# Expert-phase record loading: token records are transposed by DMA on the way from DRAM, replacing the tensor-engine transposes and the vector-engine copies

A Trainium2 kernel in raw Bass, reviewed for correctness before it was run.

## The reference

~~~python
import numpy as np
import jax
import jax.numpy as jnp
def _softmax(x, axis=-1):
    return jax.nn.softmax(x, axis=axis)
def _gelu(x):
    return jax.nn.gelu(x, approximate=True)
def _silu(x):
    return jax.nn.silu(x)
def _sigmoid(x):
    return jax.nn.sigmoid(x)
def _layernorm(x, axis=-1, eps=1e-05):
    m = jnp.mean(x, axis=axis, keepdims=True)
    v = jnp.var(x, axis=axis, keepdims=True)
    return (x - m) / jnp.sqrt(v + eps)
def _scatter_add(tgt, idx, src, axis=0):
    return tgt.at[idx].add(src)
def _segment_sum(src, seg, n):
    return jax.ops.segment_sum(src, seg, n)
kernel_name = 'mk_xattn_ffn_d1_seqx_r4_355d5a'
def setup_inputs(seed: int=0):
    np.random.seed(seed)
    _w = jnp.asarray
    def _rec_inputs():
        import jax
        import jax.numpy as jnp
        _rk = jax.random.key(seed)
        x = -0.0002928 + 1 * jax.random.normal(jax.random.fold_in(_rk, 1), (32, 128, 256), jnp.float32)
        _lenS = 128 - jax.random.randint(jax.random.fold_in(_rk, 7), (32,), 0, max(1, 128 // 4) + 1, jnp.int32)
        _lenS2 = 128 - jax.random.randint(jax.random.fold_in(_rk, 8), (32,), 0, max(1, 128 // 4) + 1, jnp.int32)
        _ctx_1024P = jax.random.normal(jax.random.fold_in(_rk, 11), (32, 16, 256), jnp.float32)
        _ctx_1024c = jax.random.dirichlet(jax.random.fold_in(_rk, 511), 0.3 * jnp.ones((16,), jnp.float32), (32, 128))
        _ctx_1024t = jnp.einsum('bsk,bkd->bsd', _ctx_1024c, _ctx_1024P)
        _ctx_1024t = _ctx_1024t * jax.lax.rsqrt(jnp.mean(jnp.square(_ctx_1024t)) + 1e-12) * 0.953939
        ctx_1024 = -1.39393e-06 + 0.999914 * (_ctx_1024t + 0.3 * jax.random.normal(jax.random.fold_in(_rk, 611), (32, 128, 256), jnp.float32))
        return (x, ctx_1024)
    x, ctx_1024 = _rec_inputs()
    def _L0_xattn_setup():
        import jax, jax.numpy as jnp
        import numpy as np
        N_HEADS = 16
        D_MODEL = 256
        D_K = D_MODEL // N_HEADS
        B, T = (2, 512)
        key = jax.random.key(seed)
        ks = jax.random.split(key, 12)
        s = 1.0 / np.sqrt(D_MODEL)
        inp = {'q': jax.random.normal(ks[0], (B, T, D_MODEL), jnp.float32), 'k': jax.random.normal(ks[1], (B, T, D_MODEL), jnp.float32), 'v': jax.random.normal(ks[2], (B, T, D_MODEL), jnp.float32), 'Wq': jax.random.normal(ks[3], (D_MODEL, D_MODEL), jnp.float32) * s, 'bq': jax.random.normal(ks[4], (D_MODEL,), jnp.float32) * s, 'Wk': jax.random.normal(ks[5], (D_MODEL, D_MODEL), jnp.float32) * s, 'bk': jax.random.normal(ks[6], (D_MODEL,), jnp.float32) * s, 'Wv': jax.random.normal(ks[7], (D_MODEL, D_MODEL), jnp.float32) * s, 'bv': jax.random.normal(ks[8], (D_MODEL,), jnp.float32) * s, 'Wo': jax.random.normal(ks[9], (D_MODEL, D_MODEL), jnp.float32) * s, 'bo': jax.random.normal(ks[10], (D_MODEL,), jnp.float32) * s, 'alpha': jnp.ones((1, N_HEADS, 1, 1), jnp.float32) * 10.0}
        return inp
    _L0_xattn_all = _L0_xattn_setup()
    _L0_xattn_in = {k: v for k, v in _L0_xattn_all.items() if k in ('Wq', 'bq', 'Wk', 'bk', 'Wv', 'bv', 'Wo', 'bo', 'alpha')}
    del _L0_xattn_all
    def _L0_ffn_setup():
        import jax, jax.numpy as jnp
        import numpy as np
        B, T, D, H, E, K = (2, 1024, 256, 1024, 8, 2)
        key = jax.random.key(seed)
        ks = jax.random.split(key, 5)
        scale = 0.02
        x = jax.random.normal(ks[0], (B, T, D), dtype=jnp.float32)
        Wr = jax.random.normal(ks[1], (D, E), dtype=jnp.float32) * scale
        W1 = jax.random.normal(ks[2], (E, D, H), dtype=jnp.float32) * scale
        b1 = jnp.zeros((E, H), dtype=jnp.float32)
        W2 = jax.random.normal(ks[3], (E, H, D), dtype=jnp.float32) * scale
        b2 = jnp.zeros((E, D), dtype=jnp.float32)
        return {'x': x, 'Wr': Wr, 'W1': W1, 'b1': b1, 'W2': W2, 'b2': b2}
    _L0_ffn_all = _L0_ffn_setup()
    _L0_ffn_in = {k: v for k, v in _L0_ffn_all.items() if k in ('Wr', 'W1', 'b1', 'W2', 'b2')}
    del _L0_ffn_all
    return {'x': x, 'ctx_1024': ctx_1024, 'L0_xattn_Wq': _L0_xattn_in['Wq'], 'L0_xattn_bq': _L0_xattn_in['bq'], 'L0_xattn_Wk': _L0_xattn_in['Wk'], 'L0_xattn_bk': _L0_xattn_in['bk'], 'L0_xattn_Wv': _L0_xattn_in['Wv'], 'L0_xattn_bv': _L0_xattn_in['bv'], 'L0_xattn_Wo': _L0_xattn_in['Wo'], 'L0_xattn_bo': _L0_xattn_in['bo'], 'L0_xattn_alpha': _L0_xattn_in['alpha'], 'L0_ffn_Wr': _L0_ffn_in['Wr'], 'L0_ffn_W1': _L0_ffn_in['W1'], 'L0_ffn_b1': _L0_ffn_in['b1'], 'L0_ffn_W2': _L0_ffn_in['W2'], 'L0_ffn_b2': _L0_ffn_in['b2']}
def reference(x, ctx_1024, L0_xattn_Wq, L0_xattn_bq, L0_xattn_Wk, L0_xattn_bk, L0_xattn_Wv, L0_xattn_bv, L0_xattn_Wo, L0_xattn_bo, L0_xattn_alpha, L0_ffn_Wr, L0_ffn_W1, L0_ffn_b1, L0_ffn_W2, L0_ffn_b2):
    import jax
    import jax.numpy as jnp
    def _L0_xattn_ref(q, k, v, Wq, bq, Wk, bk, Wv, bv, Wo, bo, alpha):
        import jax, jax.numpy as jnp
        import numpy as np
        N_HEADS = 16
        D_MODEL = 256
        D_K = D_MODEL // N_HEADS
        B, T = (2, 512)
        Bsz, Tlen, _ = q.shape
        def proj(x, W, b):
            y = x @ W + b
            return y.reshape(Bsz, Tlen, N_HEADS, D_K).transpose(0, 2, 1, 3)
        qh = proj(q, Wq, bq)
        kh = proj(k, Wk, bk)
        vh = proj(v, Wv, bv)
        scores = jnp.einsum('bhqd,bhkd->bhqk', qh, kh)
        norm_q = jnp.linalg.norm(qh, axis=-1)
        norm_k = jnp.linalg.norm(kh, axis=-1)
        D_udps = (norm_q[..., :, None] + norm_k[..., None, :]) ** 2
        D_safe = jnp.where(D_udps == 0.0, jnp.inf, D_udps)
        scores = alpha * 4.0 * scores / D_safe
        attn = jax.nn.softmax(scores, axis=-1)
        out = jnp.einsum('bhqk,bhkd->bhqd', attn, vh)
        out = out.transpose(0, 2, 1, 3).reshape(Bsz, Tlen, D_MODEL)
        return out @ Wo + bo
    def _L0_ffn_ref(x, Wr, W1, b1, W2, b2):
        import jax, jax.numpy as jnp
        import numpy as np
        B, T, D, H, E, K = (2, 1024, 256, 1024, 8, 2)
        logits = jnp.einsum('btd,de->bte', x, Wr)
        probs = jax.nn.softmax(logits, axis=-1)
        w, idx = jax.lax.top_k(probs, K)
        w = w / jnp.sum(w, axis=-1, keepdims=True)
        dispatch = jnp.sum(jax.nn.one_hot(idx, E, dtype=x.dtype) * w[..., None], axis=-2)
        h = jax.nn.gelu(jnp.einsum('btd,edh->ebth', x, W1) + b1[:, None, None, :], approximate=False)
        y = jnp.einsum('ebth,ehd->ebtd', h, W2) + b2[:, None, None, :]
        out = jnp.einsum('ebtd,bte->btd', y, dispatch)
        return out
    x = x + _L0_xattn_ref(_layernorm(x, axis=-1), ctx_1024, ctx_1024, L0_xattn_Wq, L0_xattn_bq, L0_xattn_Wk, L0_xattn_bk, L0_xattn_Wv, L0_xattn_bv, L0_xattn_Wo, L0_xattn_bo, L0_xattn_alpha)
    x = x + _L0_ffn_ref(_layernorm(x, axis=-1), L0_ffn_Wr, L0_ffn_W1, L0_ffn_b1, L0_ffn_W2, L0_ffn_b2)
    return x
_drawn_inputs = setup_inputs
def setup_inputs(seed=0):
    import zlib
    import numpy as np
    out = dict(_drawn_inputs(seed))
    spreads = {'L0_xattn_alpha': (10.0, 0.2), 'L0_ffn_b1': (0.0, 0.362), 'L0_ffn_b2': (0.0, 0.1)}
    factors = {'L0_xattn_bk': 3.395}
    for name, (base, spread) in spreads.items():
        noise = np.random.default_rng([zlib.crc32(name.encode()), seed]).standard_normal(out[name].shape)
        drawn = base * np.exp(spread * noise) if base else spread * noise
        out[name] = jnp.asarray(drawn.astype(out[name].dtype))
    for name, factor in factors.items():
        out[name] = (out[name] * factor).astype(out[name].dtype)
    return out
~~~

## The kernel before

This version passed the check below.

Parts that the change does not touch are left out, as marked.

~~~python
import itertools
from contextlib import ExitStack
import numpy as np
import concourse.bass as bass
from concourse import mybir
F32, BF16, F16, I32 = mybir.dt.float32, mybir.dt.bfloat16, mybir.dt.float16, mybir.dt.int32
ALU, ACT, AX = mybir.AluOpType, mybir.ActivationFunctionType, mybir.AxisListType
P = 128
NB, D, NH, DK = 32, 256, 16, 16
NP = NB // 2
T = NB * P
DC = D // P
NE, H = 8, 1024
HC = H // P
EPS = 1e-5
TWO = 1
SLOT = TWO * P
NSLOT = 2 * T // SLOT + NE - 1
SOON = 20
SOON_PAIR = 11
REGION = T + SLOT
REC = D + NE + 1
NSPLIT = 3
STRIP = 32
RROWS = NSPLIT * STRIP
VC = 32
X_SCALE = 2.0 ** 11
QK_SCALE = 2.0 ** 12
ONE = 1 << 23
LN2 = float(np.log(2.0))
CHAINS = {
    "dve_norms": ["mant", "ah", "parts", "coef"],
    "dve_route": ["rd", "racc", "rtok", "rpos", "ridx"],
    "dve_split": ["wdg", "wss", "wcl", "wsc"],
# ... lines 35 to 49 left out
PLACE = {event: (chain, i, len(events)) for chain, events in CHAINS.items() for i, event in enumerate(events)}
TURNS = [
# ... lines 52 to 60 left out
LATE_BANK = {"wo0": 0, "ob1": 2, "oc1": 0, "wo1": 2, "xu0": 0, "lg0": 0, "xu1": 0, "lg1": 0, "rank": 0}
def build(nc, ctx, io):
    (x, c, wq, bq, wk, bk, wv, bv, wo, bo, alpha, wr, w1, b1, w2, b2, out) = io
    sems = {}
    def sig(event):
        name = PLACE[event][0] if event in PLACE else event
        if name not in sems:
            sems[name] = ctx.enter_context(nc.semaphore(name))
# ... lines 69 to 71 left out
        return sig(event), (count - 1) * m + i + 1
    def dma(event, count):
        return sig(event), 16 * count
    turns = [(what, it + d, freed, (it + d) // 2 + 1 if what == "rank" else it + d + 1 if b is None else 2 * (it + d) + b + 1)
             for it in range(-2, NP + 3) for what, d, freed, b in TURNS
             if 0 <= it + d < NP and (what != "rank" or (it + d) % 2) and (it + d < NP - 1 or what not in LATE_BANK)]
    turns += [("wo0", NP - 1, "x10", NP), ("ob1", NP - 1, "on", 2 * NP), ("oc1", NP - 1, "ote", 2 * NP),
              ("wo1", NP - 1, "x11", NP), ("xu0", NP - 1, "xue", 2 * NP - 1), ("lg0", NP - 1, "rl_0", NP),
              ("xu1", NP - 1, "xue", 2 * NP), ("lg1", NP - 1, "rl_1", NP), ("rank", NP - 1, "rpos", NP // 2)]
    bank_of = [LATE_BANK[what] if p == NP - 1 and what in LATE_BANK else i % 3 for i, (what, p, _, _) in enumerate(turns)]
    place = {(what, p): i for i, (what, p, _, _) in enumerate(turns)}
    xrec_d = nc.dram_tensor("xrec", [NE * REGION + SLOT, REC], I32).ap()
    w2s_d = nc.dram_tensor("w2s", [NE, P, 2 * HC * D], F16).ap()
    def alloc(stack, name, shape, dt):
        return stack.enter_context(nc.sbuf_tensor(name, shape, dt))
    def bank(name, shape, dt):
        return ctx.enter_context(nc.psum_tensor(name, shape, dt))
    w1s = alloc(ctx, "w1s", [P, NE, 2, DC, H], F16)
    id16 = alloc(ctx, "id16", [P, P], F16)
    ones_f = alloc(ctx, "ones_f", [P, P], F32)
    k1 = alloc(ctx, "k1", [P, NE], I32)
    k2 = alloc(ctx, "k2", [P, NE], I32)
    kb = alloc(ctx, "kb", [P, NE], I32)
    b1t = alloc(ctx, "b1t", [P, NE, HC], F32)
    acc_cnt = alloc(ctx, "acc_cnt", [P, NE], BF16)
    ebase = alloc(ctx, "ebase", [P, 4, NE], F32)
    cnt_f = alloc(ctx, "cnt_f", [P, NE], F32)
    ones_b = alloc(ctx, "ones_b", [P, P], BF16)
    tiles_i = alloc(ctx, "tiles_i", [P, NE], I32)
    tiles = alloc(ctx, "tiles", [P, NE], F32)
    ends = alloc(ctx, "ends", [P, NE], F32)
    unit = alloc(ctx, "unit_row", [P, NE], F32)
    slot_n = alloc(ctx, "slot_n", [1, NSLOT, NE], I32)
    past = alloc(ctx, "past", [1, NSLOT, NE], F32)
    n_past = alloc(ctx, "n_past", [1, NSLOT], F32)
    start = alloc(ctx, "start", [1, NSLOT], F32)
    rowf = alloc(ctx, "rowf", [1, NSLOT], F32)
    slot_e = alloc(ctx, "slot_e", [1, NSLOT], I32)
    slot_row = alloc(ctx, "slot_row", [1, NSLOT], I32)
    mk = alloc(ctx, "mk", [P, NE], I32)
    hsc = alloc(ctx, "hsc", [P, NE], I32)
    inv1 = alloc(ctx, "inv1", [P, NE], I32)
    inv2 = alloc(ctx, "inv2", [P, NE], I32)
    cnt_i = alloc(ctx, "cnt_i", [P, NE], I32)
    s_ps = bank("s_ps", [P, 2, 512], F32)
    u_ps = bank("u_ps", [P, 1024], F32)
    pv_ps = bank("pv_ps", [P, 512], F32)
    gen = [bank(f"gen{i}", [P, 512], F32) for i in range(3)]
    def turn(what, p):
        return gen[bank_of[place[what, p]]]
    def bank_free(bank, end):
        i = max(i for i in range(end) if bank_of[i] == bank)
        return at(turns[i][2], turns[i][3])
    def pe_turn(pe, what, p):
        i = place[what, p]
        if bank_of[i] in bank_of[:i]:
            pe.wait_ge(*bank_free(bank_of[i], i))
        return turn(what, p)
    wo_sb = alloc(ctx, "wo_sb", [P, DC, D], F32)
# ... lines 131 to 161 left out
    with ExitStack() as a:
# ... lines 163 to 212 left out
        norm_bufs["lm"] = lm_bufs
        def weight_tile(which, ex, part):
            if which == 1:
                return w1s[:, ex:ex + 1, part, :, :].rearrange("p o k h -> p (o k h)")
# ... lines 217 to 225 left out
        def sync_program(sp):
            def load(b, p):
                row = (2 * p + b) * P
                if p:
                    sp.wait_ge(*at(f"xn{b}", p))
                sp.dma_start(xin[b][:, :], x[row:row + P, :]).then_inc(sig(f"ldx{b}"), 16)
                if p >= 2:
                    sp.wait_ge(*at(f"v{b}", p - 1))
                sp.dma_start(cin[b][:, p % 2, :, :].rearrange("q k t -> q (k t)"), c[row:row + P, :]).then_inc(sig(f"ldc{b}_{p % 2}"), 16)
            def residual(b, p):
                if p:
                    sp.wait_ge(*at(f"x1{b}", p))
                row = (2 * p + b) * P
                sp.dma_start(xres[b][:, :], x[row:row + P, :]).then_inc(sig(f"ldr{b}"), 16)
            def load_weights(p):
                if p:
# ... lines 242 to 244 left out
                else:
                    src = w2[p - NE:p - NE + 1, :, :].rearrange("o (k q) h -> q (o k) h", q=P)
                sp.dma_start(wl[:, :].rearrange("q (k h) -> q k h", k=DC if p < NE else HC), src).then_inc(sig("ldw"), 16)
            def store_x1(b, p):
                sp.wait_ge(*at(f"x1{b}", p + 1))
                row = (2 * p + b) * P
                sp.dma_start(out[row:row + P, :], x1[b][:, :]).then_inc(sig(f"stx{b}"), 16)
            def flat_rows(p):
                for b in range(2):
# ... lines 254 to 274 left out
            for it in range(-2, NP + 2):
# ... lines 276 to 292 left out
                if it == -2:
                    sp.wait_ge(*at("set_pool", 4))
                    for i in range(TWO):
                        row = NE * REGION + i * P
                        sp.dma_start(xrec_d[row:row + P, :], padrec[:, :]).then_inc(sig("set_pad"), 16)
                    sp.wait_ge(*at("set_dve", 2))
                    sp.dma_start(out[T:T + P, :], zrow[:, :]).then_inc(sig("set_pad"), 16)
            def load_records(s):
                j = s % U
                if s >= U:
                    sp.wait_ge(*dma(f"add{j}", s // U))
                row = sp.value_load(slot_row[0:1, s:s + 1], min_val=0, max_val=NE * REGION)
                sp.dma_start(rb[j][:, :], xrec_d[bass.ds(row, SLOT), :]).then_inc(sig(f"ldrec{j}"), 16)
            def load_w2(e):
                sp.dma_start(w2s[:, e, :, :, :].rearrange("q s k d -> q (s k d)"), w2s_d[e, :, :]).then_inc(sig(f"ldw2_{e}"), 16)
            sp.wait_ge(*at("soon", 1))
            sp.wait_ge(*dma("scat", 4 * (SOON_PAIR + 1)))
            for b in range(2):
                sp.wait_ge(*at(f"v{b}", NP))
            for s in range(U - 1):
                load_records(s)
            store_w2(NP - 1)
            sp.wait_ge(*at("pv3", NP))
            for e in range(NE - 1):
                load_w2(e)
# ... lines 318 to 327 left out
            for e in range(NE):
                row = sp.value_load(cnt_i[0:1, e:e + 1], min_val=0, max_val=T)
                sp.dma_start(xrec_d[bass.ds(row + e * REGION, SLOT), :], padrec[:, :]).then_inc(sig("pad"), 16)
            sp.wait_ge(*dma("pad", NE))
            sp.wait_ge(*dma("set_pad", TWO + 1))
            sp.wait_ge(*dma("scat", 4 * NP))
            sp.wait_ge(*at("tables", 1))
            for s in range(SOON, NSLOT):
                load_records(s)
            for b in range(2):
                sp.wait_ge(*dma(f"stx{b}", NP))
        def tensor_program(pe):
# ... lines 340 to 397 left out
            def factors(n, p):
# ... lines 399 to 403 left out
                if n or p:
                    pe.wait_ge(*at(f"th{(n - 1) % 4}", p + 1 if n else p))
                for i in range(2):
                    o = (4 * h + 2 * i) * P
# ... lines 408 to 410 left out
            def scores(n, p):
# ... lines 412 to 414 left out
                if n or p:
                    pe.wait_ge(*at(f"tw{(n - 1) % 4}", p + 1 if n else p))
                for j in range(4):
                    for i in range(2):
# ... lines 419 to 422 left out
            def turned(n, i, p):
# ... lines 424 to 432 left out
                for j in range(4):
                    for part in range(2):
                        m = mhl[h][:, part, 4 * i + j:4 * i + j + 1].to_broadcast([P, P])
                        ins = pe.matmul(g[:, j * P:(j + 1) * P], m, negb[:, :], start=False, stop=(j == 3 and part == 1))
                ins.then_inc(sig(f"tt{n}" if i else f"ta{n}"), 1)
            def values(n, p):
                b, h = divmod(n, 2)
# ... lines 440 to 446 left out
                for i in range(2):
                    pe.wait_ge(*at(f"ex{n}{i}", p + 1))
                    q = 2 * h + i
                    for j in range(4):
# ... lines 451 to 578 left out
                    values(2, it)
            W1_BYTES = 2 * 2 * DC * H
            W2_BYTES = 2 * 2 * HC * D
            GROUP = 6
            w1_flat = w1s[:, :, :, :, :].rearrange("p e s k h -> p (e s k h)").bitcast(mybir.dt.uint8)
            w2_flat = w2s[:, :, :, :, :].rearrange("p e s m d -> p (e s m d)").bitcast(mybir.dt.uint8)
            w1_base = nc.lookup_mloc(w1s.name).addr + 2 * (P - 1)
            w2_base = nc.lookup_mloc(w2s.name).addr
            def w1_offset(part, k, m):
                return 2 * ((part * DC + k) * H + m * P)
            def w2_offset(part, m):
                return 2 * (part * HC + m) * D
            def turn_records(s):
                g = xt_bank[:, 0:2 * DC * SLOT // 2].bitcast(F16)
                pe.wait_ge(*dma(f"ldrec{s % U}", s // U + 1))
                if s:
                    pe.wait_ge(*at("xte", s))
                else:
                    pe.wait_ge(*bank_free(1, len(turns)))
                for part in range(2 * DC):
                    ins = pe.transpose(g[:, part * P:(part + 1) * P],
                                       rb[s % U][:, :].bitcast(F16)[:, part * P:(part + 1) * P], id16[:, :])
                ins.then_inc(sig("xtp"), 1)
            def first_addresses(ex):
                for m in range(HC):
                    for k in range(DC):
                        for part in range(2):
                            yield ex * W1_BYTES + (w1_base + w1_offset(part, k, m))
            def second_addresses(ex):
                for m in range(HC):
                    for part in range(2):
                        yield ex * W2_BYTES + (w2_base + w2_offset(part, m))
            def first_product(s, ex):
                for q in range(QS):
                    pe.wait_ge(*at("xte", s + 1))
                    n = QS * s + q
                    if n >= HBANKS:
                        pe.wait_ge(*at("gel", n - HBANKS + 1))
                    elif n < 2:
                        pe.wait_ge(*at("tw3", NP))
                    else:
                        pe.wait_ge(*at("th3", NP))
                    for m in range(q * HB, (q + 1) * HB):
                        o = (m % HB) * SLOT
                        terms = [(k, wp, xp) for k in range(DC) for wp, xp in ((0, 0), (0, 1), (1, 0))]
                        for t, (k, wp, xp) in enumerate(terms):
                            w = w1_flat[:, bass.ds(ex * W1_BYTES + w1_offset(wp, k, m), 2 * P)].bitcast(F16)
                            ins = pe.matmul(hbank[n % HBANKS][:, o:o + SLOT], w, xt[s % 2][:, xp, k, :],
                                            start=(t == 0), stop=(t == len(terms) - 1))
                    ins.then_inc(sig("mm1"), 1)
            def second_product(s, ex, ahead):
                y = ybank[s % 2][:, 0:D]
                pe.wait_ge(sig("w2_ready"), ex + 1)
                if s >= 2:
                    pe.wait_ge(*at("yb", s - 1))
                elif s == 0:
                    pe.wait_ge(*at("osb", 2 * NP))
                else:
                    pe.wait_ge(*bank_free(2, len(turns)))
                for m in range(HC):
                    if m % HB == 0:
                        pe.wait_ge(*at("lo", QS * s + m // HB + 1))
                    for t, (wp, hp) in enumerate(((0, 0), (0, 1), (1, 0))):
                        w = w2_flat[:, bass.ds(ex * W2_BYTES + w2_offset(wp, m), 2 * D)].bitcast(F16)
                        ins = pe.matmul(y, hs[s % 3][:, hp, m, :], w, start=(m == 0 and t == 0), stop=(m == HC - 1 and t == 2))
                    for address in itertools.islice(ahead, GROUP):
                        pe.to_reg(address)
                ins.then_inc(sig("mm2"), 1)
            project_out(0, NP - 1)
            heads_back(1, NP - 1)
            for s in range(3):
                turn_records(s)
            experts = [expert_of(pe, s) for s in range(3)]
            first_product(0, experts[0])
            turn_on(1, NP - 1)
            first_product(1, experts[1])
            project_out(1, NP - 1)
            turn_y(0, NP - 1)
            for s in range(NSLOT):
                if s + 3 < NSLOT:
                    turn_records(s + 3)
                if s + 2 < NSLOT:
                    first_product(s + 2, experts[2])
                if s == 0:
                    logits(0, NP - 1)
                    turn_y(1, NP - 1)
                if s == 1:
                    logits(1, NP - 1)
                if s == 4:
                    ranks(NP - 1)
                if s + 3 < NSLOT:
                    experts.append(expert_of(pe, s + 3))
                later = second_addresses(experts[1]) if s + 1 < NSLOT else ()
                second_product(s, experts[0], itertools.chain(later, first_addresses(experts[3]) if s + 3 < NSLOT else ()))
                experts.pop(0)
        def scalar_program(act):
# ... lines 675 to 715 left out
            def factors(n, p):
                h = n % 2
                act.wait_ge(*at(f"u{n}", p + 1))
                if n >= 2 or p:
                    act.wait_ge(*at(f"tw{n ^ 2}", p + 1 if n >= 2 else p))
                act.activation(th[h][:, :], u_ps[:, :], ACT.Tanh, scale=0.5).then_inc(sig(f"th{n}"), 1)
                act.wait_ge(*at(f"th{n}", p + 1))
                act.activation(th[h][:, :], th[h][:, :], ACT.Square).then_inc(sig(f"t2{n}"), 1)
            def turned(n, i, p):
                if p == 0 and n == 0 and i == 0:
                    act.wait_ge(*at("set_a", 5))
                act.wait_ge(*at(f"tt{n}" if i else f"ta{n}", p + 1))
                if n >= 2 or p:
                    act.wait_ge(*at(f"pv{n ^ 2}", p + 1 if n >= 2 else p))
                act.activation(pt[n % 2][:, i, :], turn(f"ex{n}{i}", p)[:, :], ACT.Exp,
                               scale=escale[:, :]).then_inc(sig(f"ex{n}{i}"), 1)
            def heads_out(b, p):
                act.wait_ge(*at(f"pv{2 * b + 1}", p + 1))
# ... lines 734 to 742 left out
            def record_high(b, p):
                if p >= 4:
                    act.wait_ge(*dma("scat", 8 * (p // 2 - 1)))
                act.wait_ge(*at(f"y{b}", p + 1))
                act.activation(rec[p // 2 % 2][:, 2 * (p % 2) + b, :].bitcast(F16)[:, 0:D], xn2[b][:, :], ACT.Copy).then_inc(sig(f"rh{b}"), 1)
                act.wait_ge(*at(f"xu{b}", p + 1))
                if 2 * p + b:
# ... lines 750 to 812 left out
            def gelu(s):
# ... lines 814 to 816 left out
                for q in range(QS):
                    n = QS * s + q
                    act.wait_ge(*at("mm1", n + 1))
                    if n >= HBANKS:
                        act.wait_ge(*at("lo", n - HBANKS + 1))
                    for m in range(q * HB, (q + 1) * HB):
                        o = (m % HB) * SLOT
# ... lines 824 to 826 left out
            def store_x1(b, p):
                act.wait_ge(*at(f"x1{b}", p + 1))
                row = (2 * p + b) * P
                act.dma_start(out[row:row + P, :], x1[b][:, :]).then_inc(sig(f"stx{b}"), 16)
            for s in range(NSLOT):
                gelu(s)
# ... lines 833 to 842 left out
        def vector_program(dve):
# ... lines 844 to 849 left out
            def exponent(src, dst):
                step(dve.tensor_scalar(dst, src.bitcast(I32), 23, None, ALU.logical_shift_right))
                step(dve.tensor_scalar(dst, dst, 129.0, None, ALU.add))
                step(dve.tensor_scalar(dst, dst, 1, None, ALU.logical_shift_right))
# ... lines 854 to 856 left out
            def set_biases():
                dve.wait_ge(*dma("set_v", 2))
                dve.wait_ge(*at("set_p", 1))
                for i in range(NSPLIT):
                    row = slice(i * STRIP, i * STRIP + 1)
                    if i + 1 == NSPLIT:
                        dve.tensor_copy(bqp[row, :], bqk[row, :]).then_inc(sig("set_p"), 1)
                        break
                    dve.tensor_copy(bqt[:, :], bqk[:, :]).then_inc(sig("set_p"), 1)
                    dve.wait_ge(*at("set_p", 2 * i + 2))
                    dve.tensor_copy(bqp[row, :], bqt[row, :])
                    dve.tensor_tensor(bqk[:, :], bqk[:, :], bqt[:, :], ALU.subtract).then_inc(sig("set_p"), 1)
                    dve.wait_ge(*at("set_p", 2 * i + 3))
            def set_scales():
# ... lines 871 to 874 left out
                dve.wait_ge(*at("set_a", 2))
                dve.tensor_scalar(abig[:, :], amax[:, :].bitcast(I32), 255 * ONE, None, ALU.bitwise_and).then_inc(sig("set_a"), 1)
                dve.wait_ge(*at("set_a", 3))
                dve.tensor_scalar(abig[:, :], abig[:, :], float(ONE), None, ALU.add).then_inc(sig("set_a"), 1)
# ... lines 879 to 887 left out
            def set_buffers():
                dve.memset(ar[:, :, :, :], 0.0)
                for b in range(2):
                    dve.memset(aq[b][RROWS:RROWS + NSPLIT, :], 1.0)
                    dve.memset(ku[b][:, :, :, :, :, :], 0.0)
                    dve.memset(vz[b][:, :, :, DK + 1:VC], 0.0)
                    ins = dve.memset(vz[b][:, :, :, DK:DK + 1], 1.0)
                ins.then_inc(sig("set_dve"), 1)
                dve.memset(ones_f[:, :], 1.0)
                dve.memset(acc_cnt[:, :], 0.0)
                dve.memset(bop[:, :], 0.0)
                for i in range(NE):
                    dve.memset(rank8[:, :, i:i + 1], float(NE - i))
                dve.memset(padrec[:, :], 0)
                dve.memset(zrow[:, :], 0.0).then_inc(sig("set_dve"), 1)
                dve.wait_ge(*at("set_dve", 2))
            def set_rest():
                dve.wait_ge(*at("set_pool", 4))
                dve.tensor_copy(ebase[:, :, :], io8[:, :, :]).then_inc(sig("set_e"), 1)
                dve.wait_ge(*at("set_bvo", 1))
                dve.tensor_copy(b1t[:, :, :].rearrange("p e m -> p (e m)"), pv_ps[:, 0:NE * HC]).then_inc(sig("set_b1"), 1)
                dve.wait_ge(*at("set_b1", 1))
                dve.tensor_tensor(b1q[:, :, :], b1t[:, :, :], b1t[:, :, :], ALU.mult).then_inc(sig("set_b1"), 1)
                dve.wait_ge(*at("set_b1", 2))
                dve.tensor_reduce(b1ss[:, :], b1q[:, :, :], AX.X, ALU.add).then_inc(sig("set_b1"), 1)
                dve.tensor_tensor(bo_sb[:, :], pv_ps[:, P:P + D], bo_sb[:, :], ALU.add).then_inc(sig("set_bo"), 1)
                for i in range(NSPLIT):
                    row = slice(i * STRIP, i * STRIP + 1)
                    dve.wait_ge(*at("set_bo", 2 * i + 1))
                    if i + 1 == NSPLIT:
                        dve.tensor_copy(bop[row, :], bo_sb[row, :]).then_inc(sig("set_bo"), 1)
                        break
                    dve.tensor_copy(bot[:, :], bo_sb[0:RROWS, :]).then_inc(sig("set_bo"), 1)
                    dve.wait_ge(*at("set_bo", 2 * i + 2))
                    dve.tensor_copy(bop[row, :], bot[row, :])
                    dve.tensor_tensor(bo_sb[0:RROWS, :], bo_sb[0:RROWS, :], bot[:, :], ALU.subtract).then_inc(sig("set_bo"), 1)
            def statistics(src, b, name):
                st6, mv, var, rstd = norm_bufs[name][b]
                step(dve.bn_stats(st6[:, :], src))
                step(dve.bn_aggr(mv[:, :], st6[:, :]))
                dve.tensor_scalar(var[:, :], mv[:, 1:2], EPS, 1.0 if name == "ln" else X_SCALE ** -2, ALU.add,
                                  ALU.mult).then_inc(sig(f"{name}{b}ve"), 1)
            def means(b, p):
# ... lines 931 to 943 left out
            def mantissas(p):
                dve.wait_ge(*at("n20", p + 1))
                dve.wait_ge(*at("n21", p + 1))
                if p:
                    dve.wait_ge(*at("nln", p))
                dve.tensor_scalar(na["mant"][:, :, :], n2[:, :, :].bitcast(I32), ONE - 1, 127 * ONE,
                                  ALU.bitwise_and, ALU.bitwise_or).then_inc(sig("mant"), 1)
                step(dve.tensor_scalar(na["ex"][:, :, :], n2[:, :, :].bitcast(I32), 23, None, ALU.logical_shift_right))
                step(dve.tensor_scalar(na["exf"][:, :, :], na["ex"][:, :, :], -127.0, 0.5 * LN2, ALU.add, ALU.mult))
            def logarithms(p):
# ... lines 954 to 971 left out
                step(dve.tensor_tensor(v4(sgn), v4(na["r2"]), part(1), ALU.subtract))
                dve.tensor_copy(part(2), v4(sgn)).then_inc(sig("parts"), 1)
            def unit_coefficients(p):
                dve.wait_ge(*at("ny", p + 1))
# ... lines 976 to 995 left out
            def scores(n, p):
# ... lines 997 to 999 left out
                if n >= 2 or p:
                    dve.wait_ge(*at(f"tt{n ^ 2}", p + 1 if n >= 2 else p))
                dve.scalar_tensor_tensor(tw[h][:, :, :, :].rearrange("p i j k -> p (i j k)"), th[h][:, :], -1.0,
                                         s_ps[:, :, :].rearrange("p i k -> p (i k)"),
                                         ALU.add, ALU.mult).then_inc(sig(f"tw{n}"), 1)
                dve.wait_ge(*at(f"tw{n}", p + 1))
                if n >= 2 or p:
                    dve.wait_ge(*at(f"ml{n ^ 2}", p + 1 if n >= 2 else p))
                dve.tensor_reduce(tm[h][:, :], tw[h][:, :, :, :].rearrange("p i j k -> p (i j) k"),
                                  AX.X, ALU.max).then_inc(sig(f"tm{n}"), 1)
# ... lines 1010 to 1202 left out
            step(dve.tensor_tensor(inv2[:, :], mk[:, :], k2[:, :], ALU.add))
            dve.tensor_scalar(inv2[:, :], inv2[:, :], 155.0, float(ONE), ALU.subtract, ALU.mult).then_inc(sig("scales"), 1)
            dve.wait_ge(*at("scales", 1))
            def last_tables():
                dve.tensor_copy(cnt_i[:, :], cnt_f[:, :]).then_inc(sig("cnt_i"), 1)
                step(dve.tensor_scalar(tiles_i[:, :], cnt_f[:, :], float(SLOT - 1), None, ALU.add))
                step(dve.tensor_scalar(tiles_i[:, :], tiles_i[:, :], SLOT.bit_length() - 1, None, ALU.logical_shift_right))
                step(dve.tensor_copy(tiles[:, :], tiles_i[:, :]))
                step(dve.tensor_tensor(tiles[:, :], tiles[:, :], taken[:, :], ALU.subtract))
                step(dve.tensor_tensor_scan(ends[:, :], unit[:, :], tiles[:, :], 0.0, ALU.mult, ALU.add))
                step(dve.tensor_tensor(weight[:, :], tiles[:, :], shift[:, :], ALU.subtract))
                slots(SOON, NSLOT - SOON, ends, weight).then_inc(sig("tables"), 1)
            def take_records(s):
                dve.wait_ge(*at("xtp", s + 1))
                if s >= 2:
                    dve.wait_ge(*at("mm1", QS * (s - 1)))
                dve.tensor_copy(xt[s % 2][:, :, :, :].rearrange("p s k t -> p (s k t)"),
                                xt_bank[:, 0:2 * DC * SLOT // 2].bitcast(F16)).then_inc(sig("xte"), 1)
            def split_hidden(s, ex):
                scale = hsc[:, bass.ds(ex, 1)].bitcast(F32)
                for q in range(QS):
                    n = QS * s + q + 1
                    dve.wait_ge(*at("gel", n))
                    if s >= 3:
                        dve.wait_ge(*at("mm2", s - 2))
                    hi = hs[s % 3][:, 0, q * HB:(q + 1) * HB, :].rearrange("p m t -> p (m t)")
                    lo = hs[s % 3][:, 1, q * HB:(q + 1) * HB, :].rearrange("p m t -> p (m t)")
                    h = h32[(n - 1) % HBANKS][:, :, :].rearrange("p m t -> p (m t)")
                    dve.tensor_scalar(hi, h, scale, None, ALU.mult).then_inc(sig("hi"), 1)
                    dve.wait_ge(*at("hi", n))
                    dve.scalar_tensor_tensor(lo, h, scale, hi, ALU.mult, ALU.subtract).then_inc(sig("lo"), 1)
            def weigh(s, ex):
                j = s % U
                dve.wait_ge(*at("mm2", s + 1))
                if s == 0:
                    dve.wait_ge(*dma("ldb2", 1))
                if s:
                    dve.wait_ge(*at("yw", s))
                dve.scalar_tensor_tensor(yb[:, :], ybank[s % 2][:, 0:D], inv2[:, bass.ds(ex, 1)].bitcast(F32),
                                         b2s[:, bass.ds(ex, 1), :].rearrange("p o d -> p (o d)"),
                                         ALU.mult, ALU.add).then_inc(sig("yb"), 1)
                dve.wait_ge(*at("yb", s + 1))
                if s >= 2:
                    dve.wait_ge(*dma(f"add{(s - 2) % U}", (s - 2) // U + 1))
                dve.tensor_scalar(yw[s % 2][:, :], yb[:, :], rb[j][:, D:D + NE].bitcast(F32)[:, bass.ds(ex, 1)],
                                  None, ALU.mult).then_inc(sig("yw"), 1)
            residual(0, NP - 1)
            heads_back(1, NP - 1)
            take_records(0)
            take_records(1)
            experts = [expert_of(dve, s) for s in range(2)]
            split_hidden(0, experts[0])
            take_records(2)
            residual(1, NP - 1)
            split_hidden(1, experts[1])
            for s in range(NSLOT):
                if s + 3 < NSLOT:
                    take_records(s + 3)
                if s == 0:
                    logits(0, NP - 1)
                if s + 2 < NSLOT:
                    experts.append(expert_of(dve, s + 2))
                    split_hidden(s + 2, experts[2])
                if s == 1:
                    logits(1, NP - 1)
                weigh(s, experts[0])
                experts.pop(0)
                if s == 1:
                    choose(NP - 1)
                if s == 2:
# ... lines 1273 to 1279 left out
        def gpsimd_program(pool):
# ... lines 1281 to 1288 left out
            def set_selectors():
                pool.memset(uk[0][0:STRIP, :], 0.0)
                for m in (id16, lstrict):
                    pool.memset(m[:, :], 0.0)
                pool.iota(io8[:, :, :], [[0, 4], [REGION, NE]], base=0, channel_multiplier=0)
                pool.iota(slot_n[:, :, :], [[1, NSLOT], [0, NE]], base=0, channel_multiplier=0)
                pool.iota(tok[:, :], [[0, 1]], base=T, channel_multiplier=1).then_inc(sig("set_zero"), 1)
                pool.wait_ge(*at("set_zero", 1))
                w = uk[0][0:STRIP, :].rearrange("r (h k) -> r h k", k=P)
                pool.affine_select(out=w, in_=w, compare_op=ALU.not_equal, fill=1.0, base=0,
                                   pattern=[[-1, NH], [0, P]], channel_multiplier=1).then_inc(sig("set_pool"), 1)
                pool.affine_select(out=id16[:, :], in_=id16[:, :], compare_op=ALU.not_equal, fill=1.0, base=0,
                                   pattern=[[-1, P]], channel_multiplier=1).then_inc(sig("set_select"), 1)
                pool.affine_select(out=lstrict[:, :], in_=lstrict[:, :], compare_op=ALU.is_ge, fill=1.0, base=0,
# ... lines 1303 to 1329 left out
            def split_max(n, p):
                h = n % 2
                pool.wait_ge(*at(f"tm{n}", p + 1))
                if n >= 2 or p:
                    pool.wait_ge(*at(f"tt{n ^ 2}", p + 1 if n >= 2 else p))
                pool.tensor_copy(mhl[h][:, 0, :], tm[h][:, :]).then_inc(sig(f"mh{n}"), 1)
                pool.wait_ge(*at(f"mh{n}", p + 1))
                pool.tensor_tensor(mhl[h][:, 1, :], tm[h][:, :], mhl[h][:, 0, :], ALU.subtract).then_inc(sig(f"ml{n}"), 1)
            def record_low(b, p):
                pool.wait_ge(*at(f"rh{b}", p + 1))
                row = rec[p // 2 % 2][:, 2 * (p % 2) + b, :].bitcast(F16)
                pool.tensor_tensor(row[:, D:2 * D], xn2[b][:, :], row[:, 0:D], ALU.subtract).then_inc(sig(f"rl{b}"), 1)
            def units(p):
                pool.wait_ge(*at("coef", p + 1))
# ... lines 1344 to 1356 left out
            def scatter(t, i, p):
# ... lines 1358 to 1360 left out
                for b in range(2):
                    pool.wait_ge(*at(f"rl{b}", p + 1))
                pool.indirect_dma_start(xrec_d[:, :], bass.IndirectOffsetOnAxis(ap=idx[:, i, t:t + 1], axis=0),
                                        rec[m % 2][:, t, :], None).then_inc(sig("scat"), 16)
            for it in range(-2, NP + 3):
                if 0 <= it + 2 < NP:
# ... lines 1367 to 1399 left out
                    scatter(0, 1, it - 2)
            def add(s):
                j = s % U
                pool.wait_ge(*at("yw", s + 1))
                if s == 0:
                    for b in range(2):
                        pool.wait_ge(*dma(f"stx{b}", SOON_PAIR + 1))
                if s == SOON:
                    for b in range(2):
                        pool.wait_ge(*dma(f"stx{b}", NP))
                if s:
                    pool.wait_ge(*dma(f"add{(s - 1) % U}", (s - 1) // U + 1))
                pool.indirect_dma_start(out[:, :], bass.IndirectOffsetOnAxis(ap=rb[j][:, D + NE:D + NE + 1], axis=0),
                                        yw[s % 2][:, :], None, compute_op=ALU.add).then_inc(sig(f"add{j}"), 16)
            for b in range(2):
                norm_again(b, NP - 1)
            for b in range(2):
                record_low(b, NP - 1)
            for s in range(NSLOT):
                add(s)
                if 5 <= s < 9:
                    for i in range(2):
                        scatter(s - 5, i, NP - 1)
            pool.wait_ge(*dma("scat", 4 * NP))
            for j in range(U):
                pool.wait_ge(*dma(f"add{j}", (NSLOT - 1 - j) // U + 1))
    U = 10
    HB = 4
    QS = HC // HB
    HBANKS = 4
    with ExitStack() as f:
        rb = [alloc(f, f"rb{i}", [P, REC], I32) for i in range(U)]
        xt = [alloc(f, f"xt{i}", [P, 2, DC, SLOT], F16) for i in range(2)]
        h32 = [alloc(f, f"h32_{i}", [P, HB, SLOT], F32) for i in range(HBANKS)]
        hs = [alloc(f, f"hs{i}", [P, 2, HC, SLOT], F16) for i in range(3)]
        yw = [alloc(f, f"yw{i}", [P, D], F32) for i in range(2)]
        yb = alloc(f, "yb", [P, D], F32)
        w2s = alloc(f, "w2s_sb", [P, NE, 2, HC, D], F16)
        b2s = alloc(f, "b2s", [P, NE, D], F32)
        hbank = [s_ps[:, 0, :], s_ps[:, 1, :], u_ps[:, 0:512], u_ps[:, 512:1024]]
        xt_bank = gen[1]
        ybank = [pv_ps, gen[2]]
        with nc.Block() as block:
            @block.tensor
            def _(eng): tensor_program(eng)
            @block.scalar
            def _(eng): scalar_program(eng)
            @block.vector
            def _(eng): vector_program(eng)
            @block.gpsimd
            def _(eng): gpsimd_program(eng)
            @block.sync
            def _(eng): sync_program(eng)
INPUTS = ["x", "ctx_1024", "L0_xattn_Wq", "L0_xattn_bq", "L0_xattn_Wk", "L0_xattn_bk", "L0_xattn_Wv", "L0_xattn_bv",
          "L0_xattn_Wo", "L0_xattn_bo", "L0_xattn_alpha", "L0_ffn_Wr", "L0_ffn_W1", "L0_ffn_b1", "L0_ffn_W2",
          "L0_ffn_b2"]
def kernel(**inputs):
# ... lines 1457 to 1460 left out
    for name in INPUTS:
        a = np.asarray(inputs[name])
        if name == "L0_xattn_bv":
            a = a.reshape(DC, P).T
        shape = (T, D) if name in ("x", "ctx_1024") else (NH,) if name == "L0_xattn_alpha" else a.shape
        if name == "ctx_1024":
            a = a.reshape(NB, P, DC, P).transpose(0, 3, 2, 1)
        arrays[name] = np.ascontiguousarray(a.reshape(shape))
        args.append(nc.dram_tensor(name, shape, F32, kind="ExternalInput").ap())
    args.append(nc.dram_tensor("out", (T + P, D), F32, kind="ExternalOutput").ap())
# ... lines 1471 to 1475 left out
~~~

## The change

Each expert slot needs its 128 token records with features on the partitions. This version has the sync queue read the fp16 high and low halves from DRAM with four transposing DMAs straight into `xt`. A small fifth DMA brings the gate weights and the token index into a shortened `rb`. The tensor-engine transposes, the `xt_bank` evacuations and the `xtp`/`xte` handshakes go away. `xt` becomes ten deep, and the record is padded to 272 words so its row pitch is 1088 bytes.

~~~diff
--- before.py
+++ after.py
@@ -18,9 +18,9 @@
 NSLOT = 2 * T // SLOT + NE - 1
 SOON = 20
 SOON_PAIR = 11
 REGION = T + SLOT
-REC = D + NE + 1
+REC = 272
 NSPLIT = 3
 STRIP = 32
 RROWS = NSPLIT * STRIP
 VC = 32
@@ -80,8 +80,9 @@
               ("xu1", NP - 1, "xue", 2 * NP), ("lg1", NP - 1, "rl_1", NP), ("rank", NP - 1, "rpos", NP // 2)]
     bank_of = [LATE_BANK[what] if p == NP - 1 and what in LATE_BANK else i % 3 for i, (what, p, _, _) in enumerate(turns)]
     place = {(what, p): i for i, (what, p, _, _) in enumerate(turns)}
     xrec_d = nc.dram_tensor("xrec", [NE * REGION + SLOT, REC], I32).ap()
+    xrec_h = xrec_d.bitcast(F16)
     w2s_d = nc.dram_tensor("w2s", [NE, P, 2 * HC * D], F16).ap()
     def alloc(stack, name, shape, dt):
         return stack.enter_context(nc.sbuf_tensor(name, shape, dt))
     def bank(name, shape, dt):
@@ -301,9 +302,13 @@
                 j = s % U
                 if s >= U:
                     sp.wait_ge(*dma(f"add{j}", s // U))
                 row = sp.value_load(slot_row[0:1, s:s + 1], min_val=0, max_val=NE * REGION)
-                sp.dma_start(rb[j][:, :], xrec_d[bass.ds(row, SLOT), :]).then_inc(sig(f"ldrec{j}"), 16)
+                for part in range(2):
+                    for k in range(DC):
+                        o = (part * DC + k) * P
+                        sp.dma_start_transpose(xt[j][:, part, k, :], xrec_h[bass.ds(row, SLOT), o:o + P]).then_inc(sig(f"ldrec{j}"), 16)
+                sp.dma_start(rb[j][:, :], xrec_d[bass.ds(row, SLOT), D:D + NE + 1]).then_inc(sig(f"ldrec{j}"), 16)
             def load_w2(e):
                 sp.dma_start(w2s[:, e, :, :, :].rearrange("q s k d -> q (s k d)"), w2s_d[e, :, :]).then_inc(sig(f"ldw2_{e}"), 16)
             sp.wait_ge(*at("soon", 1))
             sp.wait_ge(*dma("scat", 4 * (SOON_PAIR + 1)))
@@ -587,19 +592,8 @@
             def w1_offset(part, k, m):
                 return 2 * ((part * DC + k) * H + m * P)
             def w2_offset(part, m):
                 return 2 * (part * HC + m) * D
-            def turn_records(s):
-                g = xt_bank[:, 0:2 * DC * SLOT // 2].bitcast(F16)
-                pe.wait_ge(*dma(f"ldrec{s % U}", s // U + 1))
-                if s:
-                    pe.wait_ge(*at("xte", s))
-                else:
-                    pe.wait_ge(*bank_free(1, len(turns)))
-                for part in range(2 * DC):
-                    ins = pe.transpose(g[:, part * P:(part + 1) * P],
-                                       rb[s % U][:, :].bitcast(F16)[:, part * P:(part + 1) * P], id16[:, :])
-                ins.then_inc(sig("xtp"), 1)
             def first_addresses(ex):
                 for m in range(HC):
                     for k in range(DC):
                         for part in range(2):
@@ -609,9 +603,9 @@
                     for part in range(2):
                         yield ex * W2_BYTES + (w2_base + w2_offset(part, m))
             def first_product(s, ex):
                 for q in range(QS):
-                    pe.wait_ge(*at("xte", s + 1))
+                    pe.wait_ge(*dma(f"ldrec{s % U}", (2 * DC + 1) * (s // U + 1)))
                     n = QS * s + q
                     if n >= HBANKS:
                         pe.wait_ge(*at("gel", n - HBANKS + 1))
                     elif n < 2:
@@ -622,9 +616,9 @@
                         o = (m % HB) * SLOT
                         terms = [(k, wp, xp) for k in range(DC) for wp, xp in ((0, 0), (0, 1), (1, 0))]
                         for t, (k, wp, xp) in enumerate(terms):
                             w = w1_flat[:, bass.ds(ex * W1_BYTES + w1_offset(wp, k, m), 2 * P)].bitcast(F16)
-                            ins = pe.matmul(hbank[n % HBANKS][:, o:o + SLOT], w, xt[s % 2][:, xp, k, :],
+                            ins = pe.matmul(hbank[n % HBANKS][:, o:o + SLOT], w, xt[s % U][:, xp, k, :],
                                             start=(t == 0), stop=(t == len(terms) - 1))
                     ins.then_inc(sig("mm1"), 1)
             def second_product(s, ex, ahead):
                 y = ybank[s % 2][:, 0:D]
@@ -645,19 +639,15 @@
                         pe.to_reg(address)
                 ins.then_inc(sig("mm2"), 1)
             project_out(0, NP - 1)
             heads_back(1, NP - 1)
-            for s in range(3):
-                turn_records(s)
             experts = [expert_of(pe, s) for s in range(3)]
             first_product(0, experts[0])
             turn_on(1, NP - 1)
             first_product(1, experts[1])
             project_out(1, NP - 1)
             turn_y(0, NP - 1)
             for s in range(NSLOT):
-                if s + 3 < NSLOT:
-                    turn_records(s + 3)
                 if s + 2 < NSLOT:
                     first_product(s + 2, experts[2])
                 if s == 0:
                     logits(0, NP - 1)
@@ -897,8 +887,10 @@
                 dve.memset(acc_cnt[:, :], 0.0)
                 dve.memset(bop[:, :], 0.0)
                 for i in range(NE):
                     dve.memset(rank8[:, :, i:i + 1], float(NE - i))
+                for b in range(2):
+                    dve.memset(rec[b][:, :, D + NE + 1:REC], 0)
                 dve.memset(padrec[:, :], 0)
                 dve.memset(zrow[:, :], 0.0).then_inc(sig("set_dve"), 1)
                 dve.wait_ge(*at("set_dve", 2))
             def set_rest():
@@ -1211,14 +1203,8 @@
                 step(dve.tensor_tensor(tiles[:, :], tiles[:, :], taken[:, :], ALU.subtract))
                 step(dve.tensor_tensor_scan(ends[:, :], unit[:, :], tiles[:, :], 0.0, ALU.mult, ALU.add))
                 step(dve.tensor_tensor(weight[:, :], tiles[:, :], shift[:, :], ALU.subtract))
                 slots(SOON, NSLOT - SOON, ends, weight).then_inc(sig("tables"), 1)
-            def take_records(s):
-                dve.wait_ge(*at("xtp", s + 1))
-                if s >= 2:
-                    dve.wait_ge(*at("mm1", QS * (s - 1)))
-                dve.tensor_copy(xt[s % 2][:, :, :, :].rearrange("p s k t -> p (s k t)"),
-                                xt_bank[:, 0:2 * DC * SLOT // 2].bitcast(F16)).then_inc(sig("xte"), 1)
             def split_hidden(s, ex):
                 scale = hsc[:, bass.ds(ex, 1)].bitcast(F32)
                 for q in range(QS):
                     n = QS * s + q + 1
@@ -1243,22 +1229,17 @@
                                          ALU.mult, ALU.add).then_inc(sig("yb"), 1)
                 dve.wait_ge(*at("yb", s + 1))
                 if s >= 2:
                     dve.wait_ge(*dma(f"add{(s - 2) % U}", (s - 2) // U + 1))
-                dve.tensor_scalar(yw[s % 2][:, :], yb[:, :], rb[j][:, D:D + NE].bitcast(F32)[:, bass.ds(ex, 1)],
+                dve.tensor_scalar(yw[s % 2][:, :], yb[:, :], rb[j][:, 0:NE].bitcast(F32)[:, bass.ds(ex, 1)],
                                   None, ALU.mult).then_inc(sig("yw"), 1)
             residual(0, NP - 1)
             heads_back(1, NP - 1)
-            take_records(0)
-            take_records(1)
             experts = [expert_of(dve, s) for s in range(2)]
             split_hidden(0, experts[0])
-            take_records(2)
             residual(1, NP - 1)
             split_hidden(1, experts[1])
             for s in range(NSLOT):
-                if s + 3 < NSLOT:
-                    take_records(s + 3)
                 if s == 0:
                     logits(0, NP - 1)
                 if s + 2 < NSLOT:
                     experts.append(expert_of(dve, s + 2))
@@ -1408,9 +1389,9 @@
                     for b in range(2):
                         pool.wait_ge(*dma(f"stx{b}", NP))
                 if s:
                     pool.wait_ge(*dma(f"add{(s - 1) % U}", (s - 1) // U + 1))
-                pool.indirect_dma_start(out[:, :], bass.IndirectOffsetOnAxis(ap=rb[j][:, D + NE:D + NE + 1], axis=0),
+                pool.indirect_dma_start(out[:, :], bass.IndirectOffsetOnAxis(ap=rb[j][:, NE:NE + 1], axis=0),
                                         yw[s % 2][:, :], None, compute_op=ALU.add).then_inc(sig(f"add{j}"), 16)
             for b in range(2):
                 norm_again(b, NP - 1)
             for b in range(2):
@@ -1427,18 +1408,17 @@
     HB = 4
     QS = HC // HB
     HBANKS = 4
     with ExitStack() as f:
-        rb = [alloc(f, f"rb{i}", [P, REC], I32) for i in range(U)]
-        xt = [alloc(f, f"xt{i}", [P, 2, DC, SLOT], F16) for i in range(2)]
+        rb = [alloc(f, f"rb{i}", [P, NE + 1], I32) for i in range(U)]
+        xt = [alloc(f, f"xt{i}", [P, 2, DC, SLOT], F16) for i in range(U)]
         h32 = [alloc(f, f"h32_{i}", [P, HB, SLOT], F32) for i in range(HBANKS)]
         hs = [alloc(f, f"hs{i}", [P, 2, HC, SLOT], F16) for i in range(3)]
         yw = [alloc(f, f"yw{i}", [P, D], F32) for i in range(2)]
         yb = alloc(f, "yb", [P, D], F32)
         w2s = alloc(f, "w2s_sb", [P, NE, 2, HC, D], F16)
         b2s = alloc(f, "b2s", [P, NE, D], F32)
         hbank = [s_ps[:, 0, :], s_ps[:, 1, :], u_ps[:, 0:512], u_ps[:, 512:1024]]
-        xt_bank = gen[1]
         ybank = [pv_ps, gen[2]]
         with nc.Block() as block:
             @block.tensor
             def _(eng): tensor_program(eng)
~~~

## The check

The check is the build for the chip, then a run in the instruction-level simulator with its race detector on. The run must end, and the outputs must be finite and agree with the reference within bounds. The ways it can end:

A. it passes
B. a data race: two accesses to the same memory (SBUF, PSUM or DRAM) that nothing orders, a PSUM bank conflict among them
C. a semaphore race: a wait that different increments can meet, or an increment or clear that is not ordered with a wait and can change what the wait sees
D. deadlock or hang: instructions wait on each other for ever, whether the build finds the cycle, the simulator stops, or the run times out
E. NaN or inf turns up in an output or on the way
F. wrong values: finite, but they differ from the reference by more than the check allows
G. a read of memory that was never written or still holds another tile's data, or an access out of bounds
H. the build refuses the kernel: no space, an operand or instruction that the hardware rules do not allow, or a check of the builder such as low-precision accumulation
I. the chip stops the program with an error

## The review, before the run

**Layout.** A record holds 512 fp16 values, high half then low half, then eight weights and the token. `o = (part * DC + k) * P` gives 0, 128, 256 and 384, the same blocks the removed `pe.transpose` calls took. Each lands in `xt[j][:, part, k, :]`, which `first_product` reads as `xt[s % U][:, xp, k, :]`. The small load takes columns `D:D + NE + 1`. The new readers use `rb[j][:, 0:NE]` and `rb[j][:, NE:NE + 1]`, so they agree. The move is bit exact.

**Unwritten bytes.** Scatter sends whole 272-word rows. The seven new words of `rec` are zeroed in `set_buffers`, before `set_dve` and well before any scatter. `padrec` is zeroed whole. No load reads columns 265 to 271.

**Semaphore counts.** Each load raises `ldrec{j}` by 5 × 16 = 80. The wait is `dma(f"ldrec{s % U}", (2 * DC + 1) * (s // U + 1))`, which is 80, 160 and so on up to 640 for slot 70. Only full totals are waited for. The next batch on `j` starts after `add{j}`, so no partial count can satisfy a wait.

**Reuse of `xt[j]` and `rb[j]`.** `load_records(s)` waits `add{j}` for slot s-10. That add follows `yw`, `mm2`, `lo`, `gel` and `mm1` of slot s-10, so the matmul reads and the weight and index reads are over. `weigh` reads `rb` after `mm2`, and the tensor engine had waited for all five loads before that.

**Ordering lost with `xte`.** `first_product(0)` no longer follows the vector engine's last `heads_back`. The PSUM guards remain: `tw3` for `s_ps`, `th3` for `u_ps`, `osb` for `pv_ps` and `bank_free(2, ...)` for `gen[2]`. `gen[1]` has no expert-phase user left. For `slot_e[20]`, `expert_of(pe, 20)` now precedes the wait on that slot's load. By then the tensor engine has consumed `lo` of slot 16, which should follow `last_tables` in vector program order. The early entries should likewise precede the vector work of the last pair.

**Deadlock.** Waits are only removed, or moved from slot s+3 to slot s+2. `xtp` and `xte` ran several counts ahead of their neighbours, so they could not share a rotating chain with them.

**SBUF aliasing, the least trusted place.** The expert buffers reuse attention memory. Ten old `rb` tiles took 10 × 1060 bytes, or 10 × 1088 if padded to 32. The new `rb` plus `xt` take 10 × (36 + 1024), or 10 × (64 + 1024), exactly the same total.

The nine early loads now end 36 or 64 bytes further, inside the old `rb[9]`. A live buffer would have to start in that sliver.

Dropping the two old `xt` tiles moves `h32`, `hs`, `yw`, `yb`, `w2s` and `b2s` down 2048 bytes. So `load_w2(0)` after `pv3` covers bytes formerly under `yw[1]` and `yb`, and gelu covers the old `xt`. This is safe if attention-only memory is dead at `pv3`. Keeping `wo_sb` and the late norm buffers outside that stack suggests it is, but the allocations of the norm buffers and of the attention tiles are not visible.

**Transpose rules.** The Trainium skill's DMA page asks for a hardware queue, a 2-byte dtype, an SBUF destination, a partition count that is a multiple of 16 and 32-byte SBUF alignment. SP issues the DMAs, fp16 is used and the blocks are 128 × 128. Inner offsets are multiples of 256 bytes. The 36-byte `rb` tiles keep `xt` aligned only if the allocator pads to 32. The source row comes from a register, as in the old load. Only SP transposes, so the two-stream corruption described there does not arise.

**Space.** The expert stack shrinks by 2 KiB. `rec` grows by about 200 bytes in total.

A 64%, B 13%, C 2%, D 2%, E 1%, F 3%, G 3%, H 11%, I 1%.

Forecast: A

## The result

The version passed the check.

## An earlier try

An earlier version of this change read memory that it had not written, or went out of bounds:

~~~text
RuntimeError: Attempt to read data for sbuf tensor rec0 (id: 56) accessed memory that's partially uninitialized
~~~

From that version to this one:

~~~diff
--- before.py
+++ after.py
@@ -882,18 +882,20 @@
                     dve.memset(ku[b][:, :, :, :, :, :], 0.0)
                     dve.memset(vz[b][:, :, :, DK + 1:VC], 0.0)
                     ins = dve.memset(vz[b][:, :, :, DK:DK + 1], 1.0)
                 ins.then_inc(sig("set_dve"), 1)
                 dve.memset(ones_f[:, :], 1.0)
                 dve.memset(acc_cnt[:, :], 0.0)
                 dve.memset(bop[:, :], 0.0)
                 for i in range(NE):
                     dve.memset(rank8[:, :, i:i + 1], float(NE - i))
+                for b in range(2):
+                    dve.memset(rec[b][:, :, D + NE + 1:REC], 0)
                 dve.memset(padrec[:, :], 0)
                 dve.memset(zrow[:, :], 0.0).then_inc(sig("set_dve"), 1)
                 dve.wait_ge(*at("set_dve", 2))
             def set_rest():
                 dve.wait_ge(*at("set_pool", 4))
                 dve.tensor_copy(ebase[:, :, :], io8[:, :, :]).then_inc(sig("set_e"), 1)
                 dve.wait_ge(*at("set_bvo", 1))
                 dve.tensor_copy(b1t[:, :, :].rearrange("p e m -> p (e m)"), pv_ps[:, 0:NE * HC]).then_inc(sig("set_b1"), 1)
                 dve.wait_ge(*at("set_b1", 1))
~~~

## Which parts matter

Each of these was run through the same check:

- the change without its part at lines 1412 to 1440 (from `pool.indirect_dma_start(out[:, :], bass.IndirectOffsetOnAxis(ap=rb[j][`) of the kernel before: was refused by the build ("IndexError: list index out of range /   line 1424, in build: @block.tensor /   line 1425, in _: def _(eng): tensor_program(eng)")

## Why

The run ended, the race detector reported nothing and the outputs agreed. What follows says which printed lines carry that, and where they run out.

**Unwritten record words.** `REC = 272` leaves words 265 to 271 that no field uses. `scatter` still sends whole rows, `rec[m % 2][:, t, :]`, so those words are read. The earlier try lacked the memset and stopped with "sbuf tensor rec0 (id: 56) accessed memory that's partially uninitialized". The only difference between that version and the passing one is `dve.memset(rec[b][:, :, D + NE + 1:REC], 0)`, so this line is decisive. `padrec` was already cleared whole.

**Depth of `xt`.** The tensor engine indexes `xt[s % U]` with `U = 10`. With the last part of the change left out, `xt` stays at two tiles. The build then stops in `tensor_program` with "list index out of range"; slot 2 is the first slot that asks for `xt[2]`. The depth also replaces an ordering. The removed `take_records` held `dve.wait_ge(*at("mm1", QS * (s - 1)))` before it refilled a two-deep `xt`. Now the sync queue waits `dma(f"add{j}", s // U)`, the add of slot s-10. That add follows `yw`, which follows `mm2`, which follows that slot's first product on the same tensor queue. Loading into `xt[s % 2]` under the same wait would let slot s overwrite data that slot s-2 may still need (not run).

**Completion counts.** One load makes four transposes and one plain copy, 5 × 16 = 80 on `ldrec{j}`. The wait is `(2 * DC + 1) * (s // U + 1)` units of 16: 80 on the first use, 160 on the second. The printed waits on it ask only for full totals, and the next group on `j` starts after `add{j}`. The old count of one would be met at 16 while other blocks could still be landing (not run).

**Readers of `rb`.** `weigh` and `add` do not wait on `ldrec`. `weigh` waits for `mm2`, which the tensor engine raises after waiting for all five loads; `add` waits for `yw`. The new columns `0:NE` and `NE:NE + 1` match a load that starts at column `D`. Keeping `D + NE` in a nine-word tile would have been out of bounds. The left-out-part run does not decide this, since the build stopped earlier.

**Layout.** Offsets 0, 128, 256 and 384 are the blocks that `pe.transpose` used to take, in the order in which `first_product` reads `xp` and `k`. Agreement with the reference confirms it.

**Ordering removed with the record turns.** The load wait for slot 20 used to precede `expert_of(pe, 20)`. Now trip 17 of the tensor loop calls `expert_of(pe, 20)`, and the load wait comes in trip 18. The pass shows that something still orders the table write before this read. `expert_of` and the call of `last_tables` are left out, so the exact line is not settled.

**Reused SBUF.** Relative to the start of the expert buffers, `h32` and the tiles allocated after it move down 2048 bytes, over memory from the attention phase. `rec` also grows, and where it lies is not shown, so the absolute shift is not known. The pass shows no unordered overlap. The printed code does not show the old tenants. Nor is the contribution of `REC = 272` to alignment isolated by any run, and nothing shown measures speed.

## On a chip

The Trainium skill, page "DMA: Bandwidth & Descriptors", asks for 32-byte SBUF alignment for a DMA transpose and says that two transposing streams in flight can corrupt each other silently. In the lines shown only the sync queue transposes; the addresses that `xt` receives, and any transposes in the lines left out, are not visible. Whether the simulator models these limits is not shown, so both points would have to be checked in the full code and on a chip (not run).

## The review in hindsight

The forecast was right. Two of its steps bear most directly on the outcome. The seven new words were followed from the whole-row scatter to the memset in `set_buffers`, which is exactly what the earlier try lacked. The five increments per load were counted as 80 and matched against the wait in `first_product`, with `add{j}` closing the reuse of `xt[j]`.

The review also noticed the less obvious loss: `expert_of(pe, 20)` now comes before that slot's load wait. It stated the replacement order only as "should follow `last_tables`". The printed lines do not settle that order, so the caution was fair.

Most of the doubt went to B, 13%, and to H, 11%; the text names SBUF aliasing as the least trusted place and leaves the alignment of `xt` open. Neither outcome came about in this check.

## What to carry to other kernels

When a record is padded for a new access, find every instruction that moves the whole row and check that the padding is written first; here the version without that memset stopped in the simulator. When one load becomes several on one semaphore, multiply every wait on that semaphore by the number of loads, and check that no later load on it can start before the wait is met, because a partial count, or one filled in part by a later load, does not say that all the data has landed. When a stage is removed, list the waits it held, those protecting reuse of its buffers and those that happened to order other reads, and find for each the wait that now does the work.
